# A change to a kernel

A Trainium2 kernel in Tile for eight cores. Each change is traced through the code before it is run; then its result is given, and at the end why.

## The inputs

From the reference program:

~~~python
kernel_name = 'mk_adj_resnorm_d1_adj_r2_81babd'
_drawn_inputs = setup_float32
def setup_float32(seed: int=0):
    np.random.seed(seed)
    _w = jnp.asarray
    def _rec_inputs():
        import jax
        import jax.numpy as jnp
        _gk = jax.random.key(0)
        x = -0.000929 + 1 * jax.random.normal(jax.random.fold_in(_gk, 1), (2048, 256), jnp.float32)
        _w = (1.0 + jnp.arange(2048, dtype=jnp.float32)) ** (-0.5)
        _w = _w / _w.mean()
        _pij = jnp.clip(0.0078125 * _w[:, None] * _w[None, :], 0.0, 1.0)
        _a = jax.random.uniform(jax.random.fold_in(_gk, 2), (2048, 2048)) < _pij
        _af = _a.astype(jnp.float32)
        _af = _af * jax.random.uniform(jax.random.fold_in(_gk, 3), (2048, 2048), jnp.float32, 0.05, 5.22011)
        adj = _af
        return (x, adj)
    x, adj = _rec_inputs()
    def _L0_gnn_setup():
        import jax, jax.numpy as jnp
        import numpy as np
        N = 1024
        HID = 256
        H = 8
        key = jax.random.key(0)
        ks = jax.random.split(key, 8)
        x = jax.random.normal(ks[0], (N, HID), dtype=jnp.float32)
        sp = jax.random.normal(ks[1], (N, N), dtype=jnp.float32)
        zero_mask = jax.random.uniform(ks[2], (N, N)) < 0.2
        spatial_encoding = jnp.where(zero_mask, 0.0, sp)
        edge_encoding = jax.random.normal(ks[3], (N, N), dtype=jnp.float32)
        s = 1.0 / np.sqrt(HID)
        Wq = jax.random.normal(ks[4], (HID, HID * H), dtype=jnp.float32) * s
        Wk = jax.random.normal(ks[5], (HID, HID * H), dtype=jnp.float32) * s
        Wv = jax.random.normal(ks[6], (HID, HID * H), dtype=jnp.float32) * s
        Wout = jax.random.normal(ks[7], (HID * H, HID), dtype=jnp.float32) * (1.0 / np.sqrt(HID * H))
        return {'x': x, 'spatial_encoding': spatial_encoding, 'edge_encoding': edge_encoding, 'Wq': Wq, 'Wk': Wk, 'Wv': Wv, 'Wout': Wout}
    _L0_gnn_all = _L0_gnn_setup()
    _L0_gnn_in = {k: v for k, v in _L0_gnn_all.items() if k in ('Wq', 'Wk', 'Wv', 'Wout')}
    del _L0_gnn_all
    return {'x': x, 'adj': adj, 'L0_gnn_Wq': _L0_gnn_in['Wq'], 'L0_gnn_Wk': _L0_gnn_in['Wk'], 'L0_gnn_Wv': _L0_gnn_in['Wv'], 'L0_gnn_Wout': _L0_gnn_in['Wout']}
def setup_float32(seed=0):
    import zlib
    import numpy as np
    out = dict(_drawn_inputs(seed))
    spreads = {}
    factors = {}
    for name, (base, spread) in spreads.items():
        noise = np.random.default_rng([zlib.crc32(name.encode()), seed]).standard_normal(out[name].shape)
        drawn = base * np.exp(spread * noise) if base else spread * noise
        out[name] = jnp.asarray(drawn.astype(out[name].dtype))
    for name, factor in factors.items():
        out[name] = (out[name] * factor).astype(out[name].dtype)
    return out
def setup_inputs():
    return {k: jnp.asarray(v).astype(jnp.bfloat16) for k, v in setup_float32(0).items()}
~~~

## The kernel

This version passes the check below.

~~~python
from contextlib import ExitStack
from concourse import bass, mybir, masks
AF = mybir.ActivationFunctionType
ALU = mybir.AluOpType
AX = mybir.AxisListType
BF = mybir.dt.bfloat16
F32 = mybir.dt.float32
N, D, H = 2048, 256, 8
GROUPS = [list(range(8))]
TINY = 1e-30
EPS = 1e-5
SENDS = [(0, 2), (2, 1), (3, 1)]
GROUPS3 = [(0,), (1, 2)]
def input_shard_spec():
    ax = ("core_a", "core_b", "hbm")
    return {
        "x": (ax, None),
        "L0_gnn_Wout": (ax, None),
    }
def kernel(tc, ins, outs):
    nc = tc.nc
    x, adj = ins["x"], ins["adj"]
    wq, wk, wv, wo = (ins["L0_gnn_" + n] for n in ("Wq", "Wk", "Wv", "Wout"))
    out = outs[0]
    with ExitStack() as es:
        cst = es.enter_context(tc.sbuf_pool(name="cst", bufs=1))
        ppool = es.enter_context(tc.sbuf_pool(name="pp", bufs=2))
        small = es.enter_context(tc.sbuf_pool(name="small", bufs=2))
        ps_a = es.enter_context(tc.psum_pool(name="ps_a", bufs=4))
        ps_y = es.enter_context(tc.psum_pool(name="ps_y", bufs=4))
        x_sb = cst.tile([128, 2, D], BF, name="x_sb")
        W = {n: cst.tile([128, 2, N], BF, name=f"w{n}", tag=f"w{n}") for n in "qkv"}
        adj_sb = cst.tile([128, 2, N], BF, name="adj_sb", tag="adj")
        wo_sb = cst.tile([128, 2, D], BF, name="wo_sb")
        xres = cst.tile([64, 4, D], BF, name="xres")
        eown = cst.tile([128, 4, 16, 64], BF, name="eown")
        eall = [cst.tile([128, 8, 16, 64], BF, name=f"eall{j}") for j in range(4)]
        yrecv = [cst.tile([64, 8, D], BF, name=f"yrecv{j}") for j in range(3)]
        oall = [cst.tile([64, 8, D], BF, name=f"oall{j}") for j in range(3)]
        yrecv3 = [cst.tile([128, n, D], BF, name=f"yrecv3{i}") for i, (_, n) in enumerate(SENDS)]
        oall3 = [cst.tile([32, 8, D], BF, name=f"oall3{i}") for i in range(2)]
        es.enter_context(tc.manual_schedule())
        identw = cst.tile([128, 256], BF, name="identw")
        ident = identw[:, 0:128]
        nc.gpsimd.memset(identw[:, 0:128], 0.0)
        nc.gpsimd.affine_select(
            out=ident, in_=ident, compare_op=ALU.not_equal, fill=1.0, base=0,
            pattern=[[-1, 128]], channel_multiplier=1)
        nc.gpsimd.memset(identw[:, 128:256], 0.0)
        nc.scalar.preload_act_table_set("natural_log_exp_and_others")
        warm = cst.tile([128, 512], BF, name="warm")
        nc.vector.memset(warm[:], 0.0)
        def load_w(nm, w, lo, hi):
            nc.sync.dma_start(out=W[nm][:, :, lo:hi], in_=w[:, lo:hi].rearrange("(t p) d -> p t d", p=128))
        nc.sync.dma_start(out=x_sb[:], in_=x[:, :].rearrange("(t p) d -> p t d", p=128))
        load_w("q", wq, 0, 512)
        load_w("q", wq, 512, 1024)
        load_w("q", wq, 1024, 2048)
        load_w("k", wk, 0, 1024)
        load_w("k", wk, 1024, 2048)
        pid = nc.sync.partition_id()
        nc.sync.dma_start(
            out=adj_sb[:], in_=adj[bass.ds(pid * 256, 256), :].rearrange("(t p) d -> p t d", p=128))
        nc.sync.dma_start(out=wo_sb[:], in_=wo[:, :].rearrange("(t p) d -> p t d", p=128))
        load_w("v", wv, 0, 1024)
        load_w("v", wv, 1024, 2048)
        nc.sync.dma_start(out=xres[:], in_=x[:, :].rearrange("(j p) d -> p j d", p=64))
        cc = es.enter_context(tc.collective(
            replica_groups=GROUPS,
            shared_outs=[t[:] for t in eall + yrecv + oall + yrecv3 + oall3],
            sems=15,
        ))
        esem, ysem, osem = cc.sems[0:4], cc.sems[4:10], cc.sems[10:15]
        wps = ps_a.tile([128, 512], F32, name="a")
        for i in range(5):
            nc.tensor.matmul(wps[:], lhsT=warm[:, 0:128], rhs=warm[:], start=True, stop=True)
        xT = cst.tile([128, 2, 256], BF, name="xT")
        xTp = cst.tile([128, 2, 256], BF, name="xTp")
        for kb in range(2):
            pt = ps_a.tile([128, 256], BF, name="a")
            for t in range(2):
                nc.tensor.transpose(pt[:, t * 128:(t + 1) * 128], x_sb[:, t, kb * 128:(kb + 1) * 128], ident)
            nc.vector.tensor_copy(
                xTp[:, kb, :].rearrange("p (g s a) -> p g s a", g=16, s=8),
                pt[:].rearrange("p (s g a) -> p g s a", s=8, g=16))
            nc.scalar.copy(xT[:, kb, :], pt[:])
        qT = cst.tile([128, 2, N], BF, name="qT")
        kT = cst.tile([128, 2, 8, 256], BF, name="kT")
        def bank(i):
            return ps_a if i % 2 else ps_y
        def proj(nm, c, xt):
            ps = bank(c).tile([128, 2, 256], F32, name="a", tag="a" if c % 2 else "y")
            for db in range(2):
                for kb in range(2):
                    nc.tensor.matmul(
                        ps[:, db, :],
                        lhsT=W[nm][:, kb, c * 256 + db * 128:c * 256 + db * 128 + 128],
                        rhs=xt[:, kb, :], start=kb == 0, stop=kb == 1)
            return ps
        def evac(i, o, a):
            if i % 2:
                nc.scalar.copy(o, a)
            else:
                nc.vector.tensor_copy(o, a)
        for c in range(8):
            ps = proj("q", c, xTp)
            evac(c, qT[:].rearrange("p t (i c) -> p t i c", c=8)[:, :, :, c], ps[:])
        for c in range(8):
            ps = proj("k", c, xT)
            evac(c, kT[:, :, c, :], ps[:])
        def e_group(g):
            pt = ps_y.tile([128, 4, 4, 64], BF, name="y")
            for ml in range(4):
                mb = g * 4 + ml
                c, hf = mb // 2, mb % 2
                for nh in range(2):
                    src = adj_sb[:, nh, :].rearrange("p (j c) -> p j c", c=8)[:, hf * 128:(hf + 1) * 128, c]
                    nc.tensor.transpose(pt[:, 2 * nh:2 * nh + 2, ml, :], src, ident)
            et = small.tile([128, 4, 4, 64], BF, name="et")
            nc.scalar.activation(et[:], pt[:], AF.Exp, scale=2.0)
            nc.vector.scalar_tensor_tensor(
                out=eown[:, :, g * 4:(g + 1) * 4, :].rearrange("p j m n -> p j (m n)"),
                in0=pt[:].rearrange("p j m n -> p j (m n)"), scalar=0.0,
                in1=et[:].rearrange("p j m n -> p j (m n)"),
                op0=ALU.not_equal, op1=ALU.mult)
        P = {}
        ysend = {}
        yp = {}
        def s_mm(j, mb):
            if mb == 0:
                P[j] = ppool.tile([128, 16, 512], BF, name="P")
            ps = ps_a.tile([128, 512], F32, name="a")
            c, hf = mb // 2, mb % 2
            for db in range(2):
                nc.tensor.matmul(ps[:], lhsT=kT[:, db, c, hf * 128:(hf + 1) * 128],
                                 rhs=qT[:, db, j * 512:(j + 1) * 512], start=db == 0, stop=db == 1)
            nc.scalar.activation(P[j][:, mb, :], ps[:], AF.Exp, scale=1.0 / 16)
        def mask(j, mb):
            pv = P[j][:, mb, :].rearrange("p (b s a) -> p b s a", b=4, s=8)
            ev = eall[j][:, :, mb, :].rearrange("p r (b a) -> p b r a", b=4)
            nc.vector.tensor_tensor(out=pv, in0=pv, in1=ev, op=ALU.mult)
        def av(j, b, m4):
            if m4 == 0:
                yp[j, b] = ps_y.tile([128, 512], F32, name="y")
                if b == 0:
                    ysend[j] = small.tile([128, 4, D], BF, name="ysend")
            for mb in range(4 * m4, 4 * m4 + 4):
                nc.tensor.matmul(yp[j, b][:, 0:D + 1], lhsT=P[j][:, mb, b * 128:(b + 1) * 128],
                                 rhs=vp[:, mb, :], start=mb == 0, stop=mb == 15)
            if m4 == 3:
                y = yp[j, b]
                rc = small.tile([128, 1], F32, name="rc")
                nc.vector.tensor_scalar_max(rc[:], y[:, D:D + 1], TINY)
                nc.vector.reciprocal(rc[:], rc[:])
                nc.vector.tensor_scalar_mul(ysend[j][:, b, :], y[:, 0:D], rc[:])
        def ln_out(t1, rows, oa, sem, dst):
            st = small.tile([64, 6], F32, name="st")
            nc.vector.bn_stats(st[0:rows], t1)
            mv = small.tile([64, 2], F32, name="mv")
            nc.vector.bn_aggr(mv[0:rows], st[0:rows])
            rs = small.tile([64, 1], F32, name="rs")
            nc.scalar.activation(rs[0:rows], mv[0:rows, 1:2], AF.Ln, bias=epst[0:rows])
            nc.scalar.activation(rs[0:rows], rs[0:rows], AF.Exp, scale=-0.5)
            o = small.tile([64, D], BF, name="o")
            nc.vector.tensor_scalar(o[0:rows], t1, mv[0:rows, 0:1], rs[0:rows], op0=ALU.subtract, op1=ALU.mult)
            cc.remote_dma_broadcast_einops(oa[:], o[0:rows], remote_sem=sem, repeat="R p f -> S p R f")
            cc.wait_inc(sem, 16, acquire=[oa[:]])
            nc.sync.dma_start(out=dst, in_=oa[:])
        def send(j):
            cc.remote_dma_broadcast_einops(
                yrecv[j][:], ysend[j][:], remote_sem=ysem[j],
                rearrange="R (S a) b c -> S (b a) R c")
            cc.wait_inc(ysem[j], 16, acquire=[yrecv[j][:]])
        tts = {}
        def fin_add(j, eng):
            tt = cst.tile([64, 7, D], F32, name="tt", tag="adj")
            t4, t2, t1 = tt[:, 0:4], tt[:, 4:6], tt[:, 6]
            eng.tensor_tensor(out=t4, in0=yrecv[j][:, 0:4], in1=yrecv[j][:, 4:8], op=ALU.add)
            eng.tensor_tensor(out=t2, in0=t4[:, 0:2], in1=t4[:, 2:4], op=ALU.add)
            eng.tensor_tensor(out=t1, in0=t2[:, 0], in1=xres[:, j], op=ALU.add)
            eng.tensor_tensor(out=t1, in0=t1, in1=t2[:, 1], op=ALU.add)
            tts[j] = t1
        def fin_ln(j):
            ln_out(tts[j], 64, oall[j], osem[j],
                   out[:, :].rearrange("(r j p) d -> j p r d", r=8, j=4)[j])
        def send3(i):
            b0, n = SENDS[i]
            cc.remote_dma_broadcast_einops(
                yrecv3[i][:], ysend[3][:, b0:b0 + n, :], remote_sem=ysem[3 + i],
                rearrange="R (S a) b c -> S (R a) b c")
            cc.wait_inc(ysem[3 + i], 16, acquire=[yrecv3[i][:]])
        r3 = {}
        def red3(g):
            ps = r3[g] = ps_a.tile([128, D], F32, name="a")
            off = 64 + 32 * g
            nc.tensor.matmul(ps[:], lhsT=identw[:, off:off + 128], rhs=x_sb[:, 1, :], start=True, stop=False)
            k = 0
            for i in GROUPS3[g]:
                for b in range(SENDS[i][1]):
                    nc.tensor.matmul(ps[:], lhsT=selw[:, 16 - 16 * k:144 - 16 * k], rhs=yrecv3[i][:, b, :],
                                     start=False, stop=k == 1)
                    k += 1
        def fin3(g):
            ln_out(r3[g][0:32], 32, oall3[g], osem[3 + g],
                   out[:, :].rearrange("(r g) d -> g r d", r=8)[192 + 32 * g:224 + 32 * g])
        selw = cst.tile([128, 160], BF, name="selw")
        nc.vector.memset(selw[:], 0.0)
        with nc.allow_low_precision(reason="sums of one 1 and zeros"):
            nc.vector.tensor_reduce(out=selw[:, 16:32], in_=ident.rearrange("p (r a) -> p a r", a=16),
                                    op=ALU.add, axis=AX.X)
        epst = cst.tile([128, 1], F32, name="epst")
        nc.vector.memset(epst[:], EPS)
        vT = cst.tile([128, 2, 8, 256], BF, name="vT", tag="wq")
        vp = cst.tile([128, 16, D + 1], BF, name="vp", tag="wk")
        nc.vector.memset(vp[:, :, D:D + 1], 1.0)
        def v1(c):
            ps = proj("v", c, xT)
            nc.vector.tensor_copy(vT[:, :, c, :], ps[:])
        def v2(c):
            ps = bank(c).tile([128, 2, 256], F32, name="a", tag="a" if c % 2 else "y")
            for hf in range(2):
                for db in range(2):
                    nc.tensor.matmul(ps[:, hf, :], lhsT=vT[:, db, c, hf * 128:(hf + 1) * 128],
                                     rhs=wo_sb[:, db, :], start=db == 0, stop=db == 1)
            nc.scalar.copy(vp[:, 2 * c:2 * c + 2, 0:D], ps[:])
        for g in range(4):
            e_group(g)
            s_mm(0, g)
        for j in range(4):
            cc.remote_dma_broadcast_einops(
                eall[j][:].rearrange("p r m n -> p r (m n)"),
                eown[:, j].rearrange("p m n -> p (m n)"),
                remote_sem=esem[j], repeat="R p f -> S p R f")
            cc.wait_inc(esem[j], 16, acquire=[eall[j][:]])
        for c in range(8):
            v1(c)
            s_mm(0, 4 + c)
        for c in range(8):
            v2(c)
            if c % 2:
                s_mm(0, 12 + c // 2)
            mask(0, 2 * c)
            mask(0, 2 * c + 1) if c < 7 else None
        mask(0, 15)
        for j in range(4):
            for st in range(16):
                if j < 3:
                    s_mm(j + 1, st)
                    if st >= 1:
                        mask(j + 1, st - 1)
                av(j, st // 4, st % 4)
                if j in (1, 2):
                    if st == 5:
                        fin_add(j - 1, nc.gpsimd)
                    if st == 7:
                        fin_ln(j - 1)
                if j == 3:
                    if st == 3:
                        fin_add(2, nc.vector)
                    if st == 7:
                        send3(0)
                        fin_ln(2)
                    if st == 11:
                        send3(1)
                    if st == 14:
                        red3(0)
            if j < 3:
                mask(j + 1, 15)
                send(j)
        send3(2)
        fin3(0)
        red3(1)
        fin3(1)
~~~

## The check

Each version is built for the chip and then run in the instruction-level simulator with its race detector on. The run must end, and the outputs must be finite and agree with the reference within bounds. A version can fail by a data race, a semaphore race, a deadlock, NaN or inf, wrong values, a read of memory that it has not written, or a refusal by the build. The simulator fills memory that was never written with NaN and refuses most reads of bytes that still belong to an earlier tile. Tile gives a tile its slot at its first write; tiles of one tag take their slots in the order in which the code first writes them, while other ready work may be reordered; a deadlock over slots is found when the kernel is built.

## Change 1, to the kernel above

~~~diff
--- before.py
+++ after.py
@@ -7,8 +7,10 @@
 F32 = mybir.dt.float32
 N, D, H = 2048, 256, 8
 GROUPS = [list(range(8))]
-TINY = 1e-30
+TINY = 1e-36
 EPS = 1e-5
+LIM_N = 800.0
+LIM_A = 10.0
 SENDS = [(0, 2), (2, 1), (3, 1)]
 GROUPS3 = [(0,), (1, 2)]
 def input_shard_spec():
@@ -39,6 +41,7 @@
         oall = [cst.tile([64, 8, D], BF, name=f"oall{j}") for j in range(3)]
         yrecv3 = [cst.tile([128, n, D], BF, name=f"yrecv3{i}") for i, (_, n) in enumerate(SENDS)]
         oall3 = [cst.tile([32, 8, D], BF, name=f"oall3{i}") for i in range(2)]
+        frecv = cst.tile([1, 8, 1], F32, name="frecv")
         es.enter_context(tc.manual_schedule())
         identw = cst.tile([128, 256], BF, name="identw")
         ident = identw[:, 0:128]
@@ -67,10 +70,11 @@
         nc.sync.dma_start(out=xres[:], in_=x[:, :].rearrange("(j p) d -> p j d", p=64))
         cc = es.enter_context(tc.collective(
             replica_groups=GROUPS,
-            shared_outs=[t[:] for t in eall + yrecv + oall + yrecv3 + oall3],
-            sems=15,
+            shared_outs=[t[:] for t in eall + yrecv + oall + yrecv3 + oall3 + [frecv]],
+            sems=18,
         ))
         esem, ysem, osem = cc.sems[0:4], cc.sems[4:10], cc.sems[10:15]
+        fsem, slow_a, slow_b = cc.sems[15:18]
         wps = ps_a.tile([128, 512], F32, name="a")
         for i in range(5):
             nc.tensor.matmul(wps[:], lhsT=warm[:, 0:128], rhs=warm[:], start=True, stop=True)
@@ -153,7 +157,7 @@
                 nc.vector.tensor_scalar_max(rc[:], y[:, D:D + 1], TINY)
                 nc.vector.reciprocal(rc[:], rc[:])
                 nc.vector.tensor_scalar_mul(ysend[j][:, b, :], y[:, 0:D], rc[:])
-        def ln_out(t1, rows, oa, sem, dst):
+        def ln(t1, rows, o):
             st = small.tile([64, 6], F32, name="st")
             nc.vector.bn_stats(st[0:rows], t1)
             mv = small.tile([64, 2], F32, name="mv")
@@ -161,8 +165,10 @@
             rs = small.tile([64, 1], F32, name="rs")
             nc.scalar.activation(rs[0:rows], mv[0:rows, 1:2], AF.Ln, bias=epst[0:rows])
             nc.scalar.activation(rs[0:rows], rs[0:rows], AF.Exp, scale=-0.5)
+            nc.vector.tensor_scalar(o, t1, mv[0:rows, 0:1], rs[0:rows], op0=ALU.subtract, op1=ALU.mult)
+        def ln_out(t1, rows, oa, sem, dst):
             o = small.tile([64, D], BF, name="o")
-            nc.vector.tensor_scalar(o[0:rows], t1, mv[0:rows, 0:1], rs[0:rows], op0=ALU.subtract, op1=ALU.mult)
+            ln(t1, rows, o[0:rows])
             cc.remote_dma_broadcast_einops(oa[:], o[0:rows], remote_sem=sem, repeat="R p f -> S p R f")
             cc.wait_inc(sem, 16, acquire=[oa[:]])
             nc.sync.dma_start(out=dst, in_=oa[:])
@@ -172,14 +178,15 @@
                 rearrange="R (S a) b c -> S (b a) R c")
             cc.wait_inc(ysem[j], 16, acquire=[yrecv[j][:]])
         tts = {}
-        def fin_add(j, eng):
+        def fin_add(yr, xr, eng=None):
+            eng = eng or nc.vector
             tt = cst.tile([64, 7, D], F32, name="tt", tag="adj")
             t4, t2, t1 = tt[:, 0:4], tt[:, 4:6], tt[:, 6]
-            eng.tensor_tensor(out=t4, in0=yrecv[j][:, 0:4], in1=yrecv[j][:, 4:8], op=ALU.add)
+            eng.tensor_tensor(out=t4, in0=yr[:, 0:4], in1=yr[:, 4:8], op=ALU.add)
             eng.tensor_tensor(out=t2, in0=t4[:, 0:2], in1=t4[:, 2:4], op=ALU.add)
-            eng.tensor_tensor(out=t1, in0=t2[:, 0], in1=xres[:, j], op=ALU.add)
+            eng.tensor_tensor(out=t1, in0=t2[:, 0], in1=xr, op=ALU.add)
             eng.tensor_tensor(out=t1, in0=t1, in1=t2[:, 1], op=ALU.add)
-            tts[j] = t1
+            return t1
         def fin_ln(j):
             ln_out(tts[j], 64, oall[j], osem[j],
                    out[:, :].rearrange("(r j p) d -> j p r d", r=8, j=4)[j])
@@ -210,6 +217,11 @@
                                     op=ALU.add, axis=AX.X)
         epst = cst.tile([128, 1], F32, name="epst")
         nc.vector.memset(epst[:], EPS)
+        ones = cst.tile([128, 1], BF, name="ones")
+        nc.vector.memset(ones[:], 1.0)
+        thr = cst.tile([128, 3], F32, name="thr")
+        nc.vector.memset(thr[:, 0:2], LIM_N)
+        nc.vector.memset(thr[:, 2:3], LIM_A * LIM_A)
         vT = cst.tile([128, 2, 8, 256], BF, name="vT", tag="wq")
         vp = cst.tile([128, 16, D + 1], BF, name="vp", tag="wk")
         nc.vector.memset(vp[:, :, D:D + 1], 1.0)
@@ -223,6 +235,103 @@
                     nc.tensor.matmul(ps[:, hf, :], lhsT=vT[:, db, c, hf * 128:(hf + 1) * 128],
                                      rhs=wo_sb[:, db, :], start=db == 0, stop=db == 1)
             nc.scalar.copy(vp[:, 2 * c:2 * c + 2, 0:D], ps[:])
+        stat = cst.tile([128, 3], F32, name="stat")
+        sq = {}
+        psn = {}
+        def bound_adj():
+            f = adj_sb[:].rearrange("p t d -> p (t d)")
+            nc.gpsimd.tensor_tensor(out=f, in0=f, in1=f, op=ALU.mult)
+            w = N
+            while w >= 256:
+                nc.gpsimd.tensor_tensor(out=f[:, 0:w], in0=f[:, 0:w], in1=f[:, w:2 * w], op=ALU.max)
+                w //= 2
+        def bound_adj_end():
+            nc.vector.tensor_reduce(out=stat[:, 2:3], in_=adj_sb[:, 0, 0:256], op=ALU.max, axis=AX.X)
+        def sq_part(nm, i):
+            if i == 0:
+                sq[nm] = cst.tile([128, 2, N], BF, name="sq", tag="wv")
+            src = qT[:] if nm == "q" else kT[:].rearrange("p t c i -> p t (c i)")
+            cs = slice(512 * i, 512 * i + 512)
+            t = sq[nm]
+            nc.vector.tensor_tensor(out=t[:, :, cs], in0=src[:, :, cs], in1=src[:, :, cs], op=ALU.mult)
+            nc.vector.tensor_tensor(out=t[:, 0, cs], in0=t[:, 0, cs], in1=t[:, 1, cs], op=ALU.add)
+        def norms(nm, col):
+            ps = ps_a.tile([128, 16], F32, name="a")
+            for i in range(16):
+                nc.tensor.matmul(ps[:, i:i + 1], lhsT=sq[nm][:, 0, 128 * i:128 * i + 128], rhs=ones[:],
+                                 start=True, stop=True)
+            nc.vector.tensor_reduce(out=stat[:, col:col + 1], in_=ps[:], op=ALU.max, axis=AX.X)
+        flag = cst.tile([128, 3], BF, name="flag")
+        fsend = cst.tile([1, 1], F32, name="fsend")
+        fint = cst.tile([1, 1], mybir.dt.int32, name="fint")
+        fsum = cst.tile([1, 1], F32, name="fsum")
+        def flag_send():
+            nc.vector.tensor_tensor(out=flag[:], in0=stat[:], in1=thr[:], op=ALU.is_gt)
+            ps = ps_a.tile([128, 16], F32, name="a")
+            nc.tensor.matmul(ps[0:1, 0:3], lhsT=ones[:], rhs=flag[:], start=True, stop=True)
+            nc.vector.tensor_reduce(out=fsend[:], in_=ps[0:1, 0:3], op=ALU.max, axis=AX.X)
+            cc.remote_dma_broadcast_einops(frecv[:], fsend[:], remote_sem=fsem, repeat="R p f -> S p R f")
+            cc.wait_inc(fsem, 16, acquire=[frecv[:]])
+        def flag_value():
+            nc.vector.tensor_reduce(out=fsum[:], in_=frecv[:, :, 0], op=ALU.max, axis=AX.X)
+            nc.vector.tensor_scalar_min(fint[:], fsum[:], 1.0)
+            return nc.values_load(fint[0:1, 0:1], min_val=0, max_val=1)
+        def exact():
+            ysl = cst.tile([128, 16, D], BF, name="ysl", tag="wv")
+            adjv = adj[:, :].rearrange("(s j b a) m -> j b s a m", s=8, j=4, b=4)
+            for g in range(16):
+                L = ppool.tile([128, N], F32, name="L", tag="P")
+                w = ppool.tile([128, 4, N], BF, name="w", tag="P")
+                at, mk, pn = w[:, 0], w[:, 1], w[:, 2]
+                pT = w[:, 3].rearrange("p (m n) -> p m n", m=16)
+                for s in range(8):
+                    nc.sync.dma_start(out=w[16 * s:16 * s + 16, 0], in_=adjv[g // 4, g % 4, s])
+                for k in range(4):
+                    ps = ps_a.tile([128, 512], F32, name="a")
+                    for db in range(2):
+                        nc.tensor.matmul(ps[:], lhsT=qT[:, db, g * 128:g * 128 + 128],
+                                         rhs=kT[:, db, 2 * k:2 * k + 2, :].rearrange("p c i -> p (c i)"),
+                                         start=db == 0, stop=db == 1)
+                    nc.scalar.activation(L[:, 512 * k:512 * k + 512], ps[:], AF.Copy, scale=1.0 / 16)
+                Lv = L[:].rearrange("p (c i) -> p c i", c=8)
+                ac = at.rearrange("p (i c) -> p c i", c=8)
+                mc = mk.rearrange("p (c i) -> p c i", c=8)
+                nc.vector.scalar_tensor_tensor(out=Lv, in0=ac, scalar=2.0, in1=Lv, op0=ALU.mult, op1=ALU.add)
+                nc.vector.tensor_scalar(mc, ac, 0.0, None, op0=ALU.not_equal)
+                nc.vector.tensor_tensor(out=L[:], in0=L[:], in1=mk, op=ALU.mult)
+                nc.vector.tensor_scalar(at, mk, 0.0, None, op0=ALU.is_equal)
+                nc.vector.scalar_tensor_tensor(out=L[:], in0=at, scalar=-1e6, in1=L[:], op0=ALU.mult, op1=ALU.add)
+                mx = small.tile([128, 1], F32, name="mx")
+                nc.vector.tensor_reduce(out=mx[:], in_=L[:], op=ALU.max, axis=AX.X)
+                nc.vector.tensor_scalar_mul(mx[:], mx[:], -1.0)
+                sm = small.tile([128, 1], F32, name="sm")
+                nc.scalar.activation(pn, L[:], AF.Exp, bias=mx[:], accum_out=sm[:])
+                nc.vector.tensor_tensor(out=pn, in0=pn, in1=mk, op=ALU.mult)
+                for k in range(2):
+                    pt = ps_y.tile([128, 8, 128], BF, name="y")
+                    for i in range(8):
+                        m = (8 * k + i) * 128
+                        nc.tensor.transpose(pt[:, i, :], pn[:, m:m + 128], ident)
+                    nc.vector.tensor_copy(pT[:, 8 * k:8 * k + 8, :], pt[:])
+                y = ps_y.tile([128, 512], F32, name="y")
+                for mb in range(16):
+                    nc.tensor.matmul(y[:, 0:D], lhsT=pT[:, mb, :], rhs=vp[:, mb, 0:D], start=mb == 0, stop=mb == 15)
+                nc.vector.reciprocal(sm[:], sm[:])
+                nc.vector.tensor_scalar_mul(ysl[:, g, :], y[:, 0:D], sm[:])
+            land = [eall[j][0:64, :, 0:4, :].rearrange("p r m n -> p r (m n)") for j in range(4)]
+            gath = [eall[j][0:64, :, 4:8, :].rearrange("p r m n -> p r (m n)") for j in range(4)]
+            for j in range(4):
+                cc.remote_dma_broadcast_einops(land[j], ysl[:, 4 * j:4 * j + 4, :], remote_sem=slow_a,
+                                               rearrange="R (S a) b c -> S (b a) R c")
+            cc.wait_inc(slow_a, 64, acquire=land)
+            osl = cst.tile([64, 4, D], BF, name="osl")
+            for j in range(4):
+                ln(fin_add(land[j], xres[:, j]), 64, osl[:, j])
+            for j in range(4):
+                cc.remote_dma_broadcast_einops(gath[j], osl[:, j], remote_sem=slow_b, repeat="R p f -> S p R f")
+            cc.wait_inc(slow_b, 64, acquire=gath)
+            for j in range(4):
+                nc.sync.dma_start(out=out[:, :].rearrange("(r j p) d -> j p r d", r=8, j=4)[j], in_=gath[j])
         for g in range(4):
             e_group(g)
             s_mm(0, g)
@@ -232,6 +341,7 @@
                 eown[:, j].rearrange("p m n -> p (m n)"),
                 remote_sem=esem[j], repeat="R p f -> S p R f")
             cc.wait_inc(esem[j], 16, acquire=[eall[j][:]])
+        bound_adj()
         for c in range(8):
             v1(c)
             s_mm(0, 4 + c)
@@ -249,14 +359,28 @@
                     if st >= 1:
                         mask(j + 1, st - 1)
                 av(j, st // 4, st % 4)
+                if j == 0:
+                    if st % 4 == 1:
+                        sq_part("k", st // 4)
+                    if st == 15:
+                        norms("k", 0)
+                        bound_adj_end()
+                if j == 1:
+                    if st in (8, 10, 12, 14):
+                        sq_part("q", st // 2 - 4)
+                if j == 2:
+                    if st == 1:
+                        norms("q", 1)
+                    if st == 3:
+                        flag_send()
                 if j in (1, 2):
                     if st == 5:
-                        fin_add(j - 1, nc.gpsimd)
+                        tts[j - 1] = fin_add(yrecv[j - 1], xres[:, j - 1], nc.gpsimd)
                     if st == 7:
                         fin_ln(j - 1)
                 if j == 3:
                     if st == 3:
-                        fin_add(2, nc.vector)
+                        tts[2] = fin_add(yrecv[2], xres[:, 2])
                     if st == 7:
                         send3(0)
                         fin_ln(2)
@@ -268,6 +392,9 @@
                 mask(j + 1, 15)
                 send(j)
         send3(2)
+        bad = flag_value()
         fin3(0)
         red3(1)
         fin3(1)
+        with tc.If(bad > 0, preferred_fallthrough_block=False):
+            exact()
~~~

### Trace

**1. Hunks in order.**
- Constants: `TINY` goes from 1e-30 to 1e-36; `LIM_N` and `LIM_A` are new.
- `frecv` [1,8,1] F32 joins `shared_outs`; `sems` goes from 15 to 18, adding `fsem, slow_a, slow_b`.
- `ln_out` is split into `ln` plus the send. `fin_add` takes APs and returns `t1`.
- `ones`, `thr`, `stat`, `flag`, `fsend`, `fint`, `fsum` are small new tiles.
- `bound_adj` squares and folds `adj_sb` in place on gpsimd. `sq_part` and `norms` use tag "wv" and ps_a. `flag_send` and `flag_value` exchange the flags.
- `exact()` uses tags "wv", "P", "adj", the PSUM tags, and parts of `eall`.
- The main loop gains calls; `tc.If(bad > 0...)` ends the kernel.

**2. TINY.** Could 1e-36 give inf or NaN? It is a normal fp32 value and its reciprocal, 1e36, is finite. A row without edges has y = 0 and sum 0, so 0·1e36 = 0. Other rows have sums far above either constant. This closes at `tensor_scalar_max(rc[:], y[:, D:D + 1], TINY)`.

**3. Space, in bytes per partition, small tiles padded to 32.**
- cst before: x_sb 1024, W with vp's 8224 in "wk" 24608, adj 8192, wo 1024, xres 2048, eown 8192, eall 65536, yrecv 12288, oall 12288, yrecv3 2048, oall3 8192, identw 512, warm 1024, xT and xTp 2048, qT and kT 16384, selw 320, epst 32: total 165760.
- pp 32768. small: et 4096, ysend 4096, o 1024, rc/st/mv/rs 256: 9472. Sum 208000.
- New: eight tiles of 32 (256), osl 2048, mx and sm 128: 2432. Sum 210432.
- `sq` and `ysl` are 8192 in "wv"; `L` is 8192 and `w` is 16384 in "P", so no slot grows.

The Trainium skill's SBUF page gives about 208 KiB usable. That leaves about 2,400, provided nothing unseen is reserved.

**4. `bound_adj`.** The tile is [128,2,2048], so f has 4096 columns. The first fold has w = 2048, taking max of 0:2048 and 2048:4096; then 1024 and 512; the last has w = 256, using 0:256 and 256:512. The result lies in columns 0:256, which `bound_adj_end` reads as `adj_sb[:, 0, 0:256]`. The counts agree. Does squaring destroy data that is still needed? All four `e_group` calls, whose transposes read `adj_sb`, stand earlier in the code, so Tile tracks the write after read. The operands are SBUF, legal for gpsimd. Consecutive Pool instructions stay on the same partitions, so no core reads another core's partitions.

**5. Tag "adj".** `tt` takes this slot at `fin_add` in j = 1, st = 5. The last reader of `adj_sb` is `bound_adj_end` at j = 0, st = 15, earlier in code order. No old-tile read follows.

**6. `sq` and tag "wv".** Its first write is at j = 0, st = 1, after all eight `v1` calls read W["v"]. For k, st = 1, 5, 9, 13 gives i = 0..3, columns 0:512 through 1536:2048; `norms("k", 0)` at st = 15 reads all of them. For q, st = 8, 10, 12, 14 gives `st // 2 - 4` = 0..3; `norms` follows at j = 2, st = 1. The q tile is first written after the k norms are issued, so the single slot is handed on without a cycle.

**7. PSUM in `norms`.** Sixteen one-column matmuls with start=True share one bank. Do later starts spoil earlier columns? Only the written bits are cleared, not the data, per the skill's PSUM page, and no column accumulates twice. VectorE reads after the sixteenth. Shapes: lhsT [128,128], rhs [128,1], out [128,1]. `flag_send` uses lhsT [128,1], rhs [128,3], out `ps[0:1, 0:3]`; also consistent. Each PSUM tile is read and freed before a fourth further one piles up behind it.

**8. Stat columns.** Columns 0 and 2 are written at j = 0 st 15, column 1 at j = 2 st 1; `flag_send` reads all three at st = 3. `thr` columns 0:2 and 2:3 are both memset.

**9. Which way does the branch go?** Each q or k vector has 256 entries of variance about 1, so squared norms lie near 256, with maxima well below 800. Adjacency is at most 5.22, squared about 27.2, below 100. Every flag is 0, every core receives eight zeros, and `bad` is 0. `exact()` is built but skipped.

**10. Flag exchange.** `fsem` is waited once to 16, with `acquire=[frecv[:]]`, in the form the other broadcasts use, but with one partition and one element. Could an early arrival meet another wait? `fsem`, `slow_a` and `slow_b` are separate indices 15, 16, 17. `fsend` is written once. `flag_value` reads `frecv[:, :, 0]`, [1,8], after the acquire. `fint` gets 0.0 as int32, within 0..1.

**11. Waiting order.** Flags depend only on each core's own q, k and adj, plus work preceding the wait, and every core issues its flag send before its flag wait. `bound_adj` follows the eall waits; all cores send their `eown` first. No cycle appears even if those waits sit on gpsimd.

**12. `fin_add`/`ln` refactor.** `tts[j-1]` is assigned at st = 5 and used at st = 7; `tts[2]` at j = 3 st 3 and used at 7. Operands are `yrecv[j]` and `xres[:, j]`, as before. `ln` writes `o[0:rows]` from the same statistics.

**13. `exact()` as built code.** Per g, `w` is first written by eight 16-partition DMAs covering 128 rows, then `L`; two "P" slots suffice and P[2], P[3] are finished. `pt` is 8·128·2 = 2048 bytes, one bank. `land` and `gath` merge (m n) with step 64, contiguous 256 elements, giving [64,8,256]. `slow_a` and `slow_b` each receive four sends of 16, matching 64. The four `tt` tiles alternate with `ln`, so the one slot is free each time. Gathered operands are legal for their engines. How the builder treats remote DMAs inside `tc.If` under a manual schedule is not visible in the printed lines.

**14. Weighing.** Nothing followed to a fault. The riskiest new access is gpsimd's in-place overwrite of `adj_sb`, closed by the order of `e_group(g)` before `bound_adj()` and of `bound_adj_end()` before the first `tt`. Remaining doubt lies in building the conditional collective and the margin of about 2,400 bytes. The forecast is a pass, with the fast path's values intact.

Verdict before the run: it passes the check (chance of passing: 75 in 100).

### Result

The version was refused by the build.

~~~text
AssertionError: tensor_tensor on nc.gpsimd: max with in0 dt.bfloat16, in1 dt.bfloat16 and out dt.bfloat16 has no Pool-engine datapath: with a floating-point out the Pool engine runs only pow, or add, subtract and mult on floating-point inputs (neuron-cc: NCC_IBIR766 "the Pool engine only supports pow/add/subtract/mult for float TensorTensor", or NCC_IXCG966 / NCC_IXCG083 when in0 is a 32- or 64-bit integer); use nc.vector.tensor_tensor
~~~

## Trying a fix

The message refuses a `max` issued as `tensor_tensor` on `nc.gpsimd` with bf16 inputs and output: with a floating-point output the Pool engine runs only pow, add, subtract and mult. `bound_adj` brings this about. Its first instruction is a `mult` and is allowed. Its loop then issues four folds with `op=ALU.max`, at w = 2048, 1024, 512 and 256, and the first of them stops the build. Change 1 added that line. The adds of `fin_add` on `nc.gpsimd` are allowed operations, and every other new max already stands on `nc.vector`. This repair takes the four folds off Pool and keeps the squares there. Placing them in `bound_adj_end`, where VectorE already reads their result, keeps VectorE from waiting for the square before the `v1` copies.

~~~diff
--- before.py
+++ after.py
@@ -242,9 +242,10 @@
             f = adj_sb[:].rearrange("p t d -> p (t d)")
             nc.gpsimd.tensor_tensor(out=f, in0=f, in1=f, op=ALU.mult)
+        def bound_adj_end():
+            f = adj_sb[:].rearrange("p t d -> p (t d)")
             w = N
             while w >= 256:
-                nc.gpsimd.tensor_tensor(out=f[:, 0:w], in0=f[:, 0:w], in1=f[:, w:2 * w], op=ALU.max)
+                nc.vector.tensor_tensor(out=f[:, 0:w], in0=f[:, 0:w], in1=f[:, w:2 * w], op=ALU.max)
                 w //= 2
-        def bound_adj_end():
             nc.vector.tensor_reduce(out=stat[:, 2:3], in_=adj_sb[:, 0, 0:256], op=ALU.max, axis=AX.X)
         def sq_part(nm, i):
~~~

VectorE runs the same four folds over the same columns, so columns 0:256 still hold the maxima that the final reduction reads. Tile orders the folds after the Pool square, and all of them precede the first `tt` in tag "adj". No tile is added, so the space total stays. The remaining risk is a second refusal hidden by the first, in the one-element broadcast, `values_load` or the collectives inside `tc.If`; it weighs more than the folds. Chance of passing: 66 in 100.

The patched version passed the check.

The run confirms that the build accepts the folds on `nc.vector` and that the check's values hold; the patched version was not run on a chip. The fault is cured: the maximum and its threshold stay, and only the four folds leave Pool, giving up their placement beside VectorE's work. No other place needs the same mend. By step 9's arithmetic `exact()` is skipped, so the pass tests its building, not its results.

## Why change 1 failed

The rule that decides is Pool's operation list for a floating-point output, and it comes from the message. Memory does not enter into it: an SBUF operand is necessary for a Pool instruction but does not make the operation available. Before the change, the kernel's `tensor_tensor` calls on gpsimd were the four in `fin_add`, all with `ALU.add`, an operation on that list.

On a chip. The build refuses this version, so no program exists and nothing reaches a chip.

The trace in hindsight. Step 4 went wrong. It ran the fold's widths correctly, then said "The operands are SBUF, legal for gpsimd." That checked memory and left out the operation and dtype. `op=ALU.max` beside the `BF` declaration of `adj_sb` was enough for anyone knowing Pool's operation list.

Step 11 also holds a statement that is true of the code's order only, and false if it is meant of execution: "`bound_adj` follows the eall waits". By default `cc.wait_inc` executes nothing and holds no engine; later accesses to the acquired buffers wait, and `bound_adj` touches none of them. The absence of a cycle does not need that claim.

Step 3's total, 210432 bytes, recounts correctly. The step 14 doubts about building the conditional collective and about the space margin are not borne out: the patched version keeps both and passes.

To carry over. When a change adds a `tensor_tensor` on `nc.gpsimd`, check the operation together with the input and output dtypes, besides the memory: the message allows floating-point output only from pow, or from add, subtract and mult on floating-point inputs.
